# Token counting in the first pass: running sums of the routing masks on the vector engine, with two matmuls in place of five

A Trainium2 kernel in raw Bass, reviewed for correctness before it was run.

## The reference

~~~python
import numpy as np
import jax
import jax.numpy as jnp
def _softmax(x, axis=-1):
    return jax.nn.softmax(x, axis=axis)
def _gelu(x):
    return jax.nn.gelu(x, approximate=True)
def _silu(x):
    return jax.nn.silu(x)
def _sigmoid(x):
    return jax.nn.sigmoid(x)
def _layernorm(x, axis=-1, eps=1e-05):
    m = jnp.mean(x, axis=axis, keepdims=True)
    v = jnp.var(x, axis=axis, keepdims=True)
    return (x - m) / jnp.sqrt(v + eps)
def _scatter_add(tgt, idx, src, axis=0):
    return tgt.at[idx].add(src)
def _segment_sum(src, seg, n):
    return jax.ops.segment_sum(src, seg, n)
kernel_name = 'mk_sandwich_d1_jaxref_r4_2f2326'
def setup_inputs(seed: int=0):
    np.random.seed(seed)
    _w = jnp.asarray
    def _L0_attn_setup():
        import jax, jax.numpy as jnp
        import numpy as np
        from jax import lax
        SHIFT = 1
        GAMMA = 0.25
        def q_shift_1d(x, shift=SHIFT, gamma=GAMMA):
            B, T, C = x.shape
            c1 = int(C * gamma)
            c2 = int(C * gamma * 2)
            fwd = jnp.pad(x[:, :T - shift, :c1], ((0, 0), (shift, 0), (0, 0)))
            bwd = jnp.pad(x[:, shift:, c1:c2], ((0, 0), (0, shift), (0, 0)))
            return jnp.concatenate([fwd, bwd, x[:, :, c2:]], axis=-1)
        def wkv_scan(w, u, k, v):
            B, T, C = k.shape
            ew = jnp.exp(w)
            def step(carry, kv):
                a, b = carry
                kt, vt = kv
                eku = jnp.exp(u + kt)
                out = (a + eku * vt) / (b + eku)
                ek = jnp.exp(kt)
                return ((a * ew + ek * vt, b * ew + ek), out)
            k_t = jnp.moveaxis(k, 1, 0)
            v_t = jnp.moveaxis(v, 1, 0)
            init = (jnp.zeros((B, C), k.dtype), jnp.zeros((B, C), k.dtype))
            _, ys = lax.scan(step, init, (k_t, v_t))
            return jnp.moveaxis(ys, 0, 1)
        key = jax.random.key(seed)
        ks = jax.random.split(key, 10)
        B, T, C = (8, 1024, 256)
        s = 1.0 / np.sqrt(C)
        return {'x': jax.random.normal(ks[0], (B, T, C), jnp.float32), 'Wk': jax.random.normal(ks[1], (C, C), jnp.float32) * s, 'Wv': jax.random.normal(ks[2], (C, C), jnp.float32) * s, 'Wr': jax.random.normal(ks[3], (C, C), jnp.float32) * s, 'Wo': jax.random.normal(ks[4], (C, C), jnp.float32) * s, 'spatial_decay': jax.random.normal(ks[5], (C,), jnp.float32), 'spatial_first': jax.random.normal(ks[6], (C,), jnp.float32), 'mix_k': jax.random.uniform(ks[7], (C,), jnp.float32), 'mix_v': jax.random.uniform(ks[8], (C,), jnp.float32), 'mix_r': jax.random.uniform(ks[9], (C,), jnp.float32)}
    _L0_attn_in = _L0_attn_setup()
    def _L0_ffn_setup():
        import jax, jax.numpy as jnp
        import numpy as np
        DIM = 256
        INTER = 256
        E = 8
        TOPK = 2
        ROUTE_SCALE = 1.0
        SHARED_INTER = 512
        B, S = (4, 512)
        def _moe_forward(x, gate_w, gate_b, w1, b1, w3, b3, w2, b2, ws1, bs1, ws3, bs3, ws2, bs2):
            Bq, Sq, D = x.shape
            xt = x.reshape(-1, D)
            logits = (xt @ gate_w.T + gate_b).astype(jnp.float32)
            scores = jax.nn.softmax(logits, axis=-1)
            top_w, top_i = jax.lax.top_k(scores, TOPK)
            weights = (top_w * ROUTE_SCALE).astype(x.dtype)
            gate_dense = jnp.sum(jax.nn.one_hot(top_i, E, dtype=x.dtype) * weights[..., None], axis=1)
            def expert(w1e, b1e, w3e, b3e, w2e, b2e):
                h = jax.nn.silu(xt @ w1e.T + b1e) * (xt @ w3e.T + b3e)
                return h @ w2e.T + b2e
            outs = jax.vmap(expert)(w1, b1, w3, b3, w2, b2)
            y = jnp.einsum('etd,te->td', outs, gate_dense)
            z = jax.nn.silu(xt @ ws1.T + bs1) * (xt @ ws3.T + bs3) @ ws2.T + bs2
            return (y + z).reshape(Bq, Sq, D)
        key = jax.random.key(seed)
        ks = jax.random.split(key, 10)
        def w(k, shape, scale=0.02):
            return jax.random.normal(k, shape, jnp.float32) * scale
        return {'x': jax.random.normal(ks[0], (B, S, DIM), jnp.float32), 'gate_w': w(ks[1], (E, DIM)), 'gate_b': jnp.zeros((E,), jnp.float32), 'w1': w(ks[2], (E, INTER, DIM)), 'b1': jnp.zeros((E, INTER), jnp.float32), 'w3': w(ks[3], (E, INTER, DIM)), 'b3': jnp.zeros((E, INTER), jnp.float32), 'w2': w(ks[4], (E, DIM, INTER)), 'b2': jnp.zeros((E, DIM), jnp.float32), 'ws1': w(ks[5], (SHARED_INTER, DIM)), 'bs1': jnp.zeros((SHARED_INTER,), jnp.float32), 'ws3': w(ks[6], (SHARED_INTER, DIM)), 'bs3': jnp.zeros((SHARED_INTER,), jnp.float32), 'ws2': w(ks[7], (DIM, SHARED_INTER)), 'bs2': jnp.zeros((DIM,), jnp.float32)}
    _L0_ffn_in = _L0_ffn_setup()
    _d = {'L0_attn_x': _L0_attn_in['x'], 'L0_attn_Wk': _L0_attn_in['Wk'], 'L0_attn_Wv': _L0_attn_in['Wv'], 'L0_attn_Wr': _L0_attn_in['Wr'], 'L0_attn_Wo': _L0_attn_in['Wo'], 'L0_attn_spatial_decay': _L0_attn_in['spatial_decay'], 'L0_attn_spatial_first': _L0_attn_in['spatial_first'], 'L0_attn_mix_k': _L0_attn_in['mix_k'], 'L0_attn_mix_v': _L0_attn_in['mix_v'], 'L0_attn_mix_r': _L0_attn_in['mix_r'], 'L0_ffn_gate_w': _L0_ffn_in['gate_w'], 'L0_ffn_gate_b': _L0_ffn_in['gate_b'], 'L0_ffn_w1': _L0_ffn_in['w1'], 'L0_ffn_b1': _L0_ffn_in['b1'], 'L0_ffn_w3': _L0_ffn_in['w3'], 'L0_ffn_b3': _L0_ffn_in['b3'], 'L0_ffn_w2': _L0_ffn_in['w2'], 'L0_ffn_b2': _L0_ffn_in['b2'], 'L0_ffn_ws1': _L0_ffn_in['ws1'], 'L0_ffn_bs1': _L0_ffn_in['bs1'], 'L0_ffn_ws3': _L0_ffn_in['ws3'], 'L0_ffn_bs3': _L0_ffn_in['bs3'], 'L0_ffn_ws2': _L0_ffn_in['ws2'], 'L0_ffn_bs2': _L0_ffn_in['bs2']}
    _x0 = _d['L0_attn_x']
    _d['L0_attn_x'] = jax.random.normal(jax.random.fold_in(jax.random.key(seed), 1), (16, 512, 256), dtype=_x0.dtype)
    del _x0
    return _d
def reference(L0_attn_x, L0_attn_Wk, L0_attn_Wv, L0_attn_Wr, L0_attn_Wo, L0_attn_spatial_decay, L0_attn_spatial_first, L0_attn_mix_k, L0_attn_mix_v, L0_attn_mix_r, L0_ffn_gate_w, L0_ffn_gate_b, L0_ffn_w1, L0_ffn_b1, L0_ffn_w3, L0_ffn_b3, L0_ffn_w2, L0_ffn_b2, L0_ffn_ws1, L0_ffn_bs1, L0_ffn_ws3, L0_ffn_bs3, L0_ffn_ws2, L0_ffn_bs2):
    def _L0_attn_ref(x, Wk, Wv, Wr, Wo, spatial_decay, spatial_first, mix_k, mix_v, mix_r):
        import jax, jax.numpy as jnp
        import numpy as np
        from jax import lax
        SHIFT = 1
        GAMMA = 0.25
        def q_shift_1d(x, shift=SHIFT, gamma=GAMMA):
            B, T, C = x.shape
            c1 = int(C * gamma)
            c2 = int(C * gamma * 2)
            fwd = jnp.pad(x[:, :T - shift, :c1], ((0, 0), (shift, 0), (0, 0)))
            bwd = jnp.pad(x[:, shift:, c1:c2], ((0, 0), (0, shift), (0, 0)))
            return jnp.concatenate([fwd, bwd, x[:, :, c2:]], axis=-1)
        def wkv_scan(w, u, k, v):
            B, T, C = k.shape
            ew = jnp.exp(w)
            def step(carry, kv):
                a, b = carry
                kt, vt = kv
                eku = jnp.exp(u + kt)
                out = (a + eku * vt) / (b + eku)
                ek = jnp.exp(kt)
                return ((a * ew + ek * vt, b * ew + ek), out)
            k_t = jnp.moveaxis(k, 1, 0)
            v_t = jnp.moveaxis(v, 1, 0)
            init = (jnp.zeros((B, C), k.dtype), jnp.zeros((B, C), k.dtype))
            _, ys = lax.scan(step, init, (k_t, v_t))
            return jnp.moveaxis(ys, 0, 1)
        B, T, C = x.shape
        xx = q_shift_1d(x)
        xk = x * mix_k + xx * (1.0 - mix_k)
        xv = x * mix_v + xx * (1.0 - mix_v)
        xr = x * mix_r + xx * (1.0 - mix_r)
        k = jnp.einsum('btc,oc->bto', xk, Wk)
        v = jnp.einsum('btc,oc->bto', xv, Wv)
        r = jnp.einsum('btc,oc->bto', xr, Wr)
        sr = jax.nn.sigmoid(r)
        wkv_out = wkv_scan(spatial_decay / T, spatial_first / T, k, v)
        return jnp.einsum('btc,oc->bto', sr * wkv_out, Wo)
    def _L0_ffn_ref(x, gate_w, gate_b, w1, b1, w3, b3, w2, b2, ws1, bs1, ws3, bs3, ws2, bs2):
        import jax, jax.numpy as jnp
        import numpy as np
        DIM = 256
        INTER = 256
        E = 8
        TOPK = 2
        ROUTE_SCALE = 1.0
        SHARED_INTER = 512
        B, S = (4, 512)
        def _moe_forward(x, gate_w, gate_b, w1, b1, w3, b3, w2, b2, ws1, bs1, ws3, bs3, ws2, bs2):
            Bq, Sq, D = x.shape
            xt = x.reshape(-1, D)
            logits = (xt @ gate_w.T + gate_b).astype(jnp.float32)
            scores = jax.nn.softmax(logits, axis=-1)
            top_w, top_i = jax.lax.top_k(scores, TOPK)
            weights = (top_w * ROUTE_SCALE).astype(x.dtype)
            gate_dense = jnp.sum(jax.nn.one_hot(top_i, E, dtype=x.dtype) * weights[..., None], axis=1)
            def expert(w1e, b1e, w3e, b3e, w2e, b2e):
                h = jax.nn.silu(xt @ w1e.T + b1e) * (xt @ w3e.T + b3e)
                return h @ w2e.T + b2e
            outs = jax.vmap(expert)(w1, b1, w3, b3, w2, b2)
            y = jnp.einsum('etd,te->td', outs, gate_dense)
            z = jax.nn.silu(xt @ ws1.T + bs1) * (xt @ ws3.T + bs3) @ ws2.T + bs2
            return (y + z).reshape(Bq, Sq, D)
        return _moe_forward(x, gate_w, gate_b, w1, b1, w3, b3, w2, b2, ws1, bs1, ws3, bs3, ws2, bs2)
    x = L0_attn_x
    x = x + _layernorm(_L0_attn_ref(_layernorm(x, axis=-1), L0_attn_Wk, L0_attn_Wv, L0_attn_Wr, L0_attn_Wo, L0_attn_spatial_decay, L0_attn_spatial_first, L0_attn_mix_k, L0_attn_mix_v, L0_attn_mix_r), axis=-1)
    x = x + _layernorm(_L0_ffn_ref(_layernorm(x, axis=-1), L0_ffn_gate_w, L0_ffn_gate_b, L0_ffn_w1, L0_ffn_b1, L0_ffn_w3, L0_ffn_b3, L0_ffn_w2, L0_ffn_b2, L0_ffn_ws1, L0_ffn_bs1, L0_ffn_ws3, L0_ffn_bs3, L0_ffn_ws2, L0_ffn_bs2), axis=-1)
    return x
_drawn_inputs = setup_inputs
def setup_inputs(seed=0):
    import zlib
    import numpy as np
    out = dict(_drawn_inputs(seed))
    spreads = {'L0_ffn_gate_b': (0.0, 0.1),
     'L0_ffn_b1': (0.0, 0.8),
     'L0_ffn_b3': (0.0, 0.8),
     'L0_ffn_b2': (0.0, 0.1),
     'L0_ffn_bs1': (0.0, 0.1),
     'L0_ffn_bs3': (0.0, 0.1),
     'L0_ffn_bs2': (0.0, 0.1)}
    factors = {'L0_attn_spatial_first': 200.0}
    for name, (base, spread) in spreads.items():
        noise = np.random.default_rng([zlib.crc32(name.encode()), seed]).standard_normal(out[name].shape)
        drawn = base * np.exp(spread * noise) if base else spread * noise
        out[name] = jnp.asarray(drawn.astype(out[name].dtype))
    for name, factor in factors.items():
        out[name] = (out[name] * factor).astype(out[name].dtype)
    return out
~~~

## The kernel before

This version passed the check below.

Parts that the change does not touch are left out, as marked.

~~~python
from contextlib import ExitStack
import concourse.bass as bass
from concourse import mybir
F32 = mybir.dt.float32
F32R = mybir.dt.float32r
ALU = mybir.AluOpType
ACT = mybir.ActivationFunctionType
P = 128
EPS = 1e-5
NOBODY = 1e9
SLOT_TILE = 256
def inside(s, n):
    return not isinstance(s, int) or 0 <= s < n
def wait(eng, sem, count):
    if not isinstance(count, int) or count > 0:
        eng.wait_ge(sem, count)
def hold(pool, scratch, held, step, *waits):
    for sem, count in waits:
        wait(pool, sem, count)
    wait(pool, held, step)
    pool.tensor_tensor(scratch[:, 0:1], scratch[:, 1:2], scratch[:, 1:2], ALU.add).then_inc(held, 1)
SCALES = 2
EPSILON, MINUS_HALF, MINUS_ONE = range(3)
# ... lines 24 to 62 left out
def first_pass(nc, x, attn_w, mix, decay, first, ident, tri, ones, ffn_w, shared_biases, gate_w, gate_b, experts,
               region_start, numbers, limits, tile_slots, land_base, expert_w, w_split, gates, count, tile_of, x1_dram,
               shared_y, slots_x, expert_biases, eye, own_rows, own_s, early):
    SEQS, T, C = x.shape
    SUBS = T // P
    ROW = slots_x.shape[1]
    CC = C // P
    SHIFTED = C // 4
    Q = shared_biases.shape[2]
    E = gate_w.shape[2]
    TILES = tile_slots.shape[1]
    LIMITS = limits.shape[1]
    REGION = slots_x.shape[0] // (E + 1)
    TILE = SUBS * P
    HALF_W = expert_w.shape[1] // SEQS
    W_ALL = w_split.shape[1] // E
    W13, W2 = 4 * HALF_W // 3, 2 * HALF_W // 3
    PART = W13 // 2
    assert W13 - HALF_W < PART < HALF_W
    assert SEQS == 2 * E and W_ALL % 2 == 0
    assert CC == 2 and SUBS == 4 and 2 * SHIFTED == P and T == 512 and SEQS % 2 == 0 and Q == 4
    K, V, R = range(3)
    HERE, SHIFT, REST = range(3)
    with ExitStack() as ctx:
        def sb(name, shape, dt=F32):
            return ctx.enter_context(nc.sbuf_tensor(f"f_{name}", shape, dt))
        def psum(name, shape):
            return ctx.enter_context(nc.psum_tensor(f"f_{name}", shape, F32))
        def sem(name):
            return ctx.enter_context(nc.semaphore(f"f_{name}"))
        def in_w_room(p, at, n):
            return early["w_room"][p][:, at:at + n]
        KVR_COLS, WO_COLS = 9 * C, CC * C
        TAIL = KVR_COLS + WO_COLS
        w_hi, w_lo = (in_w_room(p, 0, KVR_COLS).rearrange("p (w a n) -> p w a n", w=3, a=3) for p in range(2))
        wo_hi, wo_lo = (in_w_room(p, KVR_COLS, WO_COLS).rearrange("p (a n) -> p a n", a=CC) for p in range(2))
        w13 = {h: sb(f"w13_{h}", [P, 2, CC, Q * P], F32R) for h in ("hi", "lo")}
        w2 = {h: sb(f"w2_{h}", [P, Q, C], F32R) for h in ("hi", "lo")}
        gw_both = in_w_room(1, TAIL, 2 * CC * E).rearrange("p (a n) -> p a n", a=CC)
        gw = {"hi": gw_both[:, :, 0:E], "lo": gw_both[:, :, E:2 * E]}
        bias = sb("bias", [P, 2, Q])
# ... lines 104 to 155 left out
        x1 = [x1_room[:, p, :, :] for p in range(2)]
        xf = [sb(f"xf{p}", [P, SUBS, ROW]) for p in range(2)]
        f_hi = [sb(f"f_hi{p}", [P, CC, T], F32R) for p in range(2)]
        f_lo = [sb(f"f_lo{p}", [P, CC, T], F32R) for p in range(2)]
        h_room = sb("h_room", [P, Q + 2, T])
        h, act_h = [h_room[:, q, :] for q in range(Q)], [h_room[:, Q + p, :] for p in range(2)]
        h_hi = sb("h_hi", [P, Q, T], F32R)
        h_lo = sb("h_lo", [P, Q, T], F32R)
        late_xf = early["rows_room"][:, 0:SUBS * ROW].rearrange("p (j c) -> p j c", c=ROW)
        y = early["shared_y"]
        tri_s, ones_s = (in_w_room(0, TAIL + n * P, P) for n in range(2))
        lg = sb("lg", [P, SUBS, E])
        best = sb("best", [P, SUBS, 8])
        best_at = sb("best_at", [P, SUBS, 8], mybir.dt.uint32)
        chosen_no = sb("chosen_no", [P, SUBS, 2])
        chosen = sb("chosen", [P, SUBS, 2, E])
        below = sb("below", [P, SUBS, E])
        prob = sb("prob", [P, SUBS, E])
        prob_sum = sb("prob_sum", [P, SUBS])
        gate_of = sb("gate_of", [P, SUBS, 2])
        weighed = sb("weighed", [P, SUBS, 2, E])
        mask = in_w_room(1, TAIL + 2 * CC * E, (2 * SUBS + 1) * E).rearrange("p (j e) -> p j e", e=E)
        pos = sb("pos", [P, SUBS, E])
        picked = sb("picked", [P, SUBS, 2, E])
        slot = sb("slot", [P, SUBS, 2])
        at = [sb(f"at{p}", [P, SUBS, 2], mybir.dt.uint32) for p in range(2)]
        PAIR, FEW = SLOT_TILE // P, 32
        spare_row = den[0][:, 0:4 * PAIR].rearrange("p (a j) -> p a j", j=PAIR)
        spare_at = sb("spare_at", [P, 4, PAIR], mybir.dt.uint32)
        warm = sb("warm", [P, 2])
        W13_COLS, FFN_COLS = 2 * CC * Q * P, 3 * CC * Q * P
        w_all = x1_room[:, :, :, :].rearrange("p a b n -> p (a b n)").rearrange("p (w c n) -> p w c n", w=4, c=CC)
        w_mixed = exps_room[:, :, :].rearrange("p a n -> p (a n)")[:, 0:9 * C].rearrange("p (w a n) -> p w a n", w=3, a=3)
        ffn_raw = h_room[:, :, :].rearrange("p a n -> p (a n)")
        gw_raw = lg[:, 0:CC, :]
        mix_c, unmix, both = (best[:, n, 0:3 * CC].rearrange("p (w c) -> p w c", w=3) for n in range(3))
        assert FFN_COLS == (Q + 2) * T and W13_COLS + Q * C == FFN_COLS
        nobody = x_in[1][:, :, :].rearrange("p j c -> p (j c)")[:, SUBS * C - ROW:].rearrange("p (j c) -> p j c", c=ROW)
        free_slot = sb("free_slot", [1, E], mybir.dt.int32)
        tokens_of = sb("tokens_of", [P, E])
        over = xn[:, :, :].rearrange("p j c -> p (j c)")[:, SUBS * C - E * LIMITS:].rearrange("p (e n) -> p e n", e=E)
        assert TILES * E + max(E * LIMITS, ROW) <= SUBS * C
        used = sb("used", [P, E])
        ends = sb("ends", [P, E + 1])
# ... lines 200 to 224 left out
        logits_ps = shared_ps[:, 0:SUBS * 2 * E].rearrange("p (j e) -> p j e", e=2 * E)
        before_ps = shared_ps[:, 0:(SUBS + 1) * E].rearrange("p (j e) -> p j e", e=E)
        consts_done = sem("consts_done")
        zs_cleared = sem("zs_cleared")
# ... lines 229 to 295 left out
        CONSTS = 12
        TABLE_STEPS = 16
        RANK_STEPS, PLACE_STEPS = 5, 6
        block = ctx.enter_context(nc.Block())
        LOOP = (4, SEQS - 2)
        THIRD, SECOND, LAST = SEQS - 3, SEQS - 2, SEQS - 1
        f_ps = (k_ps, r_ps)
        late_y_ps = [bank[:, :].rearrange("p (j n) -> p j n", n=C) for bank in (shared_ps, k_ps)]
        late_logits_ps = v_ps[:, 0:SUBS * 2 * E].rearrange("p (j e) -> p j e", e=2 * E)
        late_before_ps = v_ps[:, 0:(SUBS + 1) * E].rearrange("p (j e) -> p j e", e=E)
        def late_h_ps(q):
            return (turn_ps[:, 0, :], turn_ps[:, 1, :]) if q % 2 else (h1_ps[:, :], h3_ps[:, :])
        def late_h(s, q):
            if s == LAST:
                return z_hi[:, q, :] if q < CC else g_hi[:, q - CC, :]
            return h_hi[:, q, :]
        def late_h_low(s, q):
            if s == LAST:
                return z_lo[:, q, :] if q < CC else g_lo[:, q - CC, :]
            return h_lo[:, q, :]
        def late_y(s, half):
            return x_res[1][:, half * 2:half * 2 + 2, :] if s == SECOND else y[half][:, :, :]
        def xf_of(s, p):
            return late_xf if isinstance(s, int) and s == LAST else xf[p]
        def words(ap):
            return ap.bitcast(F32)
        def flat(w):
            return w.rearrange("p a b n -> p (a b n)") if len(w.shape) == 4 else w.rearrange("p a n -> p (a n)")
        @block.sync
        def _(sp):
# ... lines 326 to 363 left out
            def body(i, par):
# ... lines 365 to 387 left out
                if inside(i, SEQS):
                    half = i % 2 if isinstance(i, int) else par
                    sp.wait_ge(w_lo_ready, i + 1)
                    for low, words in ((0, w_high[:, :].bitcast(F32)), (1, w_raw[:, :])):
                        if half == 0:
                            at = i * (W_ALL // 2) + low * PART
                            sp.dma_start(w_split[:, bass.ds(at, PART)], words[:, 0:PART]).then_inc(w_stored, 16)
                            sp.dma_start(w_split[:, bass.ds(at + 2 * PART, HALF_W - PART)], words[:, PART:])\
                                .then_inc(w_stored, 16)
                        else:
                            at = (i - 1) * (W_ALL // 2)
                            sp.dma_start(w_split[:, bass.ds(at + (1 + low) * PART + HALF_W, W13 - HALF_W)],
                                         words[:, 0:W13 - HALF_W]).then_inc(w_stored, 16)
                            sp.dma_start(w_split[:, bass.ds(at + 2 * W13 + 4 + low * W2, W2)], words[:, W13 - HALF_W:])\
                                .then_inc(w_stored, 16)
                n = i + 1
# ... lines 404 to 413 left out
            def late_store_y(s, half):
                sp.wait_ge(y_read, 2 * s + half + 1)
                at = (s * 2 + half) * (T // 2)
                sp.dma_start(by_tiles(shared_y[bass.ds(at, T // 2), :]), late_y(s, half))\
                    .then_inc(late_y_stored if s == SECOND else y_stored[half], 16)
            late_store_y(SECOND, 0)
            def first_rows(n):
                load_rows(sp, tile_of, slots_x, n, early["rows"][n], early["rows_loaded"][n])
            def first_weights(n):
                load_weights(sp, tile_of, w_split, n, W_ALL, *early["weights"][n])
            sp.wait_ge(tiling, TABLE_STEPS)
            sp.wait_ge(w_stored, 64 * SEQS)
# ... lines 426 to 447 left out
        def _(pe):
            pe.wait_ge(first_consts_in, 16 * 3)
            def turn(s):
                if not inside(s, SEQS):
                    return
                pe.wait_ge(xn_ready, s + 1)
                wait(pe, on_ready, min(s - 1, SEQS) if isinstance(s, int) else s - 1)
                for c in range(CC):
                    for j in range(SUBS):
# ... lines 457 to 482 left out
            def project(s):
# ... lines 484 to 486 left out
                if isinstance(s, int) and s == 0:
                    pe.wait_ge(wo_lo_ready, 1)
                wait(pe, zlo_ready, min(s + 2, SEQS) if isinstance(s, int) else s + 2)
                if not (isinstance(s, int) and s == LAST):
                    wait(pe, flo_ready, 2 * s)
# ... lines 492 to 503 left out
                for c in range(CC):
                    for j in range(SUBS):
                        last = pe.transpose(turn_ps[:, c, j * P:(j + 1) * P], xf[p][:, j, c * P:(c + 1) * P], eye[:, :])
                    last.then_inc(f_turned, 1)
            def route(s, p):
                if not inside(s, SEQS):
                    return
                pe.wait_ge(flo_ready, 2 * s + 2)
                wait(pe, counts_read, s)
                wait(pe, y_read, 2 * s - 2)
                if isinstance(s, int) and s == 0:
                    pe.wait_ge(gw_lo_ready, 1)
                for j in range(SUBS):
                    for n, (a, c, cols) in enumerate(((f_hi, 0, 2 * E), (f_lo, 0, E), (f_lo, 1, E), (f_hi, 1, 2 * E))):
                        last = pe.matmul(logits_ps[:, j, 0:cols], a[p][:, c, j * P:(j + 1) * P], gw_both[:, c, 0:cols],
                                         start=(n == 0), stop=(n == 3))
                last.then_inc(logits_done, 1)
            def count_tokens(s):
                if not inside(s, SEQS):
                    return
                pe.wait_ge(mask_ready, s + 1)
                for back in range(SUBS + 1):
                    last = pe.matmul(before_ps, (ones_s if back else tri_s)[:, :], mask[:, SUBS - back:2 * SUBS + 1 - back, :],
                                     start=(back == 0), stop=(back == SUBS))
                last.then_inc(counted, 1)
            def inner(s, p, q):
                if not inside(s, SEQS):
                    return
                if q == 0:
                    pe.wait_ge(flo_ready, 2 * s + 2)
                    if isinstance(s, int) and s == 0:
                        pe.wait_ge(w13_lo_ready, 1)
                for which, out, read in ((0, h1_ps, silu_ready), (1, h3_ps, h_ready)):
                    wait(pe, read, s * Q + q)
                    n = 0
                    for c in range(CC):
                        for a, b in ((w13["hi"], f_hi), (w13["hi"], f_lo), (w13["lo"], f_hi)):
                            last = pe.matmul(out[:, :], a[:, which, c, q * P:(q + 1) * P], b[p][:, c, :],
                                             start=(n == 0), stop=(n == 5))
                            n += 1
                last.then_inc(inner_done, 1)
            def outer(s, half):
                if not inside(s, SEQS):
                    return
                if half == 0:
                    pe.wait_ge(first_hlo_ready, (s + 1) * 2)
                    pe.wait_ge(hlo_ready, (s + 1) * 2)
                    if isinstance(s, int) and s == 0:
                        pe.wait_ge(w2_lo_ready, 1)
                    pe.wait_ge(counts_read, min(s + 2, SEQS) if isinstance(s, int) else s + 2)
                else:
                    pe.wait_ge(y_read, 2 * s + 1)
                for j in range(SUBS // 2):
# ... lines 557 to 566 left out
                pe.wait_ge(exps_ready, 6 * SEQS)
                if s == LAST:
                    pe.wait_ge(flo_ready, 2 * s)
                for c in range(CC):
                    for j in range(SUBS):
                        last = pe.transpose(f_ps[c][:, j * P:(j + 1) * P], xf_of(s, s % 2)[:, j, c * P:(c + 1) * P],
                                            eye[:, :])
                    last.then_inc(f_turned, 1)
            def late_route(s):
                pe.wait_ge(flo_ready, 2 * s + 2)
                pe.wait_ge(ekv_ready, 2 * SEQS)
                if s == LAST:
                    pe.wait_ge(counts_read, s)
                p = s % 2
                for j in range(SUBS):
                    for n, (a, c, cols) in enumerate(((f_hi, 0, 2 * E), (f_lo, 0, E), (f_lo, 1, E), (f_hi, 1, 2 * E))):
                        last = pe.matmul(late_logits_ps[:, j, 0:cols], a[p][:, c, j * P:(j + 1) * P], gw_both[:, c, 0:cols],
                                         start=(n == 0), stop=(n == 3))
                last.then_inc(logits_done, 1)
            def late_count(s):
                pe.wait_ge(mask_ready, s + 1)
                for back in range(SUBS + 1):
                    last = pe.matmul(late_before_ps, (ones_s if back else tri_s)[:, :],
                                     mask[:, SUBS - back:2 * SUBS + 1 - back, :], start=(back == 0), stop=(back == SUBS))
                last.then_inc(counted, 1)
            def late_inner(s, q):
                at = s * Q + q
                pe.wait_ge(flo_ready, 2 * s + 2)
                if s == SECOND and q == 1:
                    pe.wait_ge(on_ready, SEQS)
                for which, out, read in ((0, late_h_ps(q)[0], silu_ready), (1, late_h_ps(q)[1], h_ready)):
                    pe.wait_ge(read, at if (s, q) == (SECOND, 0) else at - 1)
                    n = 0
                    for c in range(CC):
                        for a, b in ((w13["hi"], f_hi), (w13["hi"], f_lo), (w13["lo"], f_hi)):
                            last = pe.matmul(out, a[:, which, c, q * P:(q + 1) * P], b[s % 2][:, c, :],
                                             start=(n == 0), stop=(n == 5))
                            n += 1
                last.then_inc(inner_done, 1)
            def late_outer(s, half):
                if s == THIRD:
                    pe.wait_ge(first_hlo_ready, (s + 1) * 2)
                    pe.wait_ge(hlo_ready, (s + 1) * 2)
                    pe.wait_ge(y_read, 2 * s + half)
                    out = y_ps
                else:
                    pe.wait_ge(late_hlo_ready, (s + 1 - SECOND) * Q)
                    if s == LAST or half == 0:
                        pe.wait_ge(y_read, 2 * s if s == SECOND else 2 * s - 1 + half)
                    out = late_y_ps[half]
                for j in range(SUBS // 2):
# ... lines 618 to 683 left out
        def _(act):
# ... lines 685 to 749 left out
            def normalise_x1(s, p):
                if not inside(s, SEQS):
                    return
                if isinstance(s, int) and s == LAST:
                    act.wait_ge(den_ready, 2 * SEQS)
                else:
                    wait(act, sent[p], landed(s - 2, p, 2 * SUBS))
                wait(act, f_turned, 2 * s - 2)
# ... lines 758 to 825 left out
            def late_h_high(s, q):
                act.wait_ge(h_ready, s * Q + q + 1)
                if s == LAST:
                    act.wait_ge(kvr_done, 2 * SEQS)
                    act.wait_ge(o_done, SEQS)
                else:
                    act.wait_ge(y_done, 2 * s)
                act.activation(late_h(s, q), h[q][:, :], ACT.Copy).then_inc(hhi_ready, 1)
            def late_read_y(s, half):
                act.wait_ge(y_done, 2 * s + half + 1)
                if s == SECOND:
                    act.wait_ge(x1_ready, SEQS)
                else:
                    act.wait_ge(y_stored[half], 16 * SECOND)
                act.activation(late_y(s, half), late_y_ps[half], ACT.Copy).then_inc(y_read, 1)
# ... lines 841 to 924 left out
            high_w(1)
            normalise_o(0, 0)
            g_high(1, 0)
            high(2)
            exps(1, 1)
            numerator(1, 1)
            normalise_x1(0, 0)
            f_high(0, 0, 0)
            f_high(0, 0, 1)
            g_high(1, 1)
            steps(act, body, 2, *LOOP, LAST)
            finish()
        @block.vector
        def _(dve):
            dve.memset(zs_hi[0:SHIFTED, 0:1].bitcast(F32), 0.0)
            dve.memset(zs_hi[SHIFTED:P, T - 1:T].bitcast(F32), 0.0)
            dve.memset(zs_lo[0:SHIFTED, 0:1].bitcast(F32), 0.0)
            dve.memset(zs_lo[SHIFTED:P, T - 1:T].bitcast(F32), 0.0)
            for c in range(CC):
                dve.memset(a_sum[c][:, 0:1], 0.0)
                last = dve.memset(b_sum[c][:, 0:1], 0.0)
            dve.memset(mask[:, :, :].bitcast(F32), 0.0)
            last.then_inc(zs_cleared, 1)
            dve.memset(gates[:, :, E:E + 1], 1.0)
            def moments(k, s, p, src):
                for j in range(SUBS):
                    last = dve.bn_stats(stats[k][p][:, j, :], src[:, j, :])
                last.then_inc(stats_taken[k], 1)
                dve.wait_ge(stats_taken[k], s + 1)
                wait(dve, rstd_ready[k], s - 1)
            def aggregate(k, s, p):
                if not inside(s, SEQS):
                    return
                for j in range(SUBS):
                    last = dve.bn_aggr(totals[k][p][:, j, :], stats[k][p][:, j, :])
                last.then_inc(stats_ready[k], 1)
            def moments_x(s, p):
                if inside(s, SEQS):
                    dve.wait_ge(x_loaded[p], landed(s, p))
                    moments(LN_X, s, p, x_in[p])
            def low(s):
                if inside(s, SEQS):
                    dve.wait_ge(zhi_ready, s + 1)
# ... lines 968 to 1012 left out
            def product(s, q):
# ... lines 1014 to 1016 left out
                if q < 2:
                    wait(dve, first_hlo_ready, (s - 1) * 2 + q + 1)
                else:
                    wait(dve, hlo_ready, (s - 1) * 2 + q - 1)
                dve.scalar_tensor_tensor(out=h[q][:, :], in0=h3_ps[:, :], scalar=bias[:, 1, q:q + 1],
# ... lines 1022 to 1041 left out
                dve.tensor_tensor(shift[:, 0:1], lg[:, 0, 0:1], logits[:, 0, 0:1], ALU.add)
            def rank_experts(s):
                if not inside(s, SEQS):
                    return
                def then(ins, n):
                    ins.then_inc(ranking, 1)
                    dve.wait_ge(ranking, s * RANK_STEPS + n)
                for j in range(SUBS):
                    last = dve.max(best[:, j, :], lg[:, j, :])
                then(last, 3)
                wait(dve, prob_ready, s)
                dve.tensor_tensor(below[:, :, :], best[:, :, :], best[:, :, 0:1].to_broadcast([P, SUBS, E]),
                                  ALU.subtract).then_inc(below_ready, 1)
                for j in range(SUBS):
                    last = dve.max_index(best_at[:, j, :], best[:, j, :], lg[:, j, :])
                then(last, 4)
                then(dve.tensor_copy(chosen_no[:, :, :], best_at[:, :, 0:2]), 5)
                dve.tensor_tensor(chosen[:, :, :, :], expert_s[:, None, None, :].to_broadcast([P, SUBS, 2, E]),
                                  chosen_no[:, :, :, None].to_broadcast([P, SUBS, 2, E]), ALU.is_equal)\
                    .then_inc(chosen_ready, 1)
                dve.wait_ge(chosen_ready, s + 1)
                dve.tensor_tensor(mask[:, SUBS:2 * SUBS, :], chosen[:, :, 0, :], chosen[:, :, 1, :], ALU.add)\
                    .then_inc(mask_ready, 1)
            def read_counts(s, before=before_ps):
                if not inside(s, SEQS):
                    return
                dve.wait_ge(counted, s + 1)
                dve.tensor_tensor(pos[:, :, :], before[:, 0:SUBS, :], by_rows(count, E), ALU.add).then_inc(placing, 1)
                dve.wait_ge(prob_ready, s + 1)
                dve.tensor_reduce(prob_sum[:, :], prob[:, :, :], mybir.AxisListType.X, ALU.add).then_inc(placing, 1)
                dve.wait_ge(placing, s * PLACE_STEPS + 2)
                dve.tensor_tensor(count[:, :], count[:, :], before[:, SUBS, :], ALU.add).then_inc(counts_read, 1)
            def place(s, p):
                if not inside(s, SEQS):
                    return
                tiles = bass.ds(s * SUBS, SUBS)
                def then(ins, n):
                    ins.then_inc(placing, 1)
                    dve.wait_ge(placing, s * PLACE_STEPS + n)
                dve.tensor_tensor(picked[:, :, :, :], chosen[:, :, :, :],
                                  pos[:, :, None, :].to_broadcast([P, SUBS, 2, E]), ALU.mult)
                then(dve.reciprocal(gate_of[:, :, 0], prob_sum[:, :]), 3)
                dve.tensor_reduce(slot[:, :, :], picked[:, :, :, :], mybir.AxisListType.X, ALU.add)
                then(dve.tensor_tensor(gate_of[:, :, 1], prob[:, :, 1], gate_of[:, :, 0], ALU.mult), 4)
                then(dve.tensor_tensor(weighed[:, :, :, :], chosen[:, :, :, :],
                                       gate_of[:, :, :, None].to_broadcast([P, SUBS, 2, E]), ALU.mult), 5)
                wait(dve, sent[p], landed(s - 2, p, 2 * SUBS))
# ... lines 1089 to 1110 left out
            def expert_ends():
                def then(ins):
                    done[0] += 1
                    ins.then_inc(tiling, 1)
# ... lines 1115 to 1119 left out
                dve.memset(one[:, :], 1.0)
                then(dve.tensor_tensor(tokens_of[:, :], count[:, :], region_s[:, :], ALU.subtract))
                then(dve.tensor_tensor(over[:, :, :], tokens_of[:, :, None].to_broadcast([P, E, LIMITS]),
                                       limits_s[:, None, :].to_broadcast([P, E, LIMITS]), ALU.is_gt))
                then(dve.tensor_reduce(used[:, :], over[:, :, :], mybir.AxisListType.X, ALU.add))
                then(dve.tensor_scalar(used[:, :], used[:, :], float(SLOT_TILE), None, ALU.mult))
                then(dve.tensor_tensor_scan(ends[:, 1:E + 1], one[:, :].to_broadcast([P, E]), used[:, :], 0.0, ALU.mult,
                                            ALU.add))
            def tile_bounds():
                def then(ins):
                    done[0] += 1
                    ins.then_inc(tiling, 1)
                    dve.wait_ge(tiling, done[0])
                slots_at = tile_no[:, :, None].to_broadcast([P, TILES, E])
                dve.tensor_tensor(began[:, :, :], slots_at, ends[:, None, 0:E].to_broadcast([P, TILES, E]), ALU.is_ge)
                then(dve.tensor_tensor(ended[:, :, :], slots_at, ends[:, None, 1:E + 1].to_broadcast([P, TILES, E]),
                                       ALU.is_ge))
                then(dve.tensor_tensor(at_tile[:, :, :], began[:, :, :], ended[:, :, :], ALU.subtract))
                then(dve.tensor_tensor(shift[:, :], region_s[:, :], ends[:, 0:E], ALU.subtract))
                then(dve.tensor_tensor(began[:, :, :], shift[:, None, :].to_broadcast([P, TILES, E]),
                                       tile_no[:, :, None].to_broadcast([P, TILES, E]), ALU.add))
                then(dve.tensor_tensor(at_tile[:, :, :], at_tile[:, :, :], began[:, :, :], ALU.mult))
            def tile_tables():
                def then(ins):
                    done[0] += 1
                    ins.then_inc(tiling, 1)
                    dve.wait_ge(tiling, done[0])
                dve.tensor_reduce(number[:, :], at_tile[:, :, :], mybir.AxisListType.X, ALU.add)
                then(dve.tensor_scalar(unused[:, :], ended[:, :, E - 1], float(E * REGION), None, ALU.mult))
                then(dve.tensor_tensor(tile_of["start"][:, :], number[:, :], unused[:, :], ALU.add))
                then(dve.tensor_reduce(number[:, :], ended[:, :, :], mybir.AxisListType.X, ALU.add))
                then(dve.tensor_scalar(expert_no[:, :], number[0:1, :], float(E - 1), None, ALU.min))
                dve.tensor_copy(tile_of["slot"][:, :], tile_of["start"][0:1, :])
                dve.tensor_copy(tile_of["expert"][:, :], expert_no[:, :])
# ... lines 1154 to 1156 left out
                dve.tensor_copy(tile_of["land"][:, 0:1], land_s[:, 0:1])
                then(dve.tensor_tensor(same_as[:, 1:TILES], expert_no[:, 1:TILES], expert_no[:, 0:TILES - 1],
                                       ALU.is_equal))
                then(dve.scalar_tensor_tensor(out=tile_of["land"][:, 1:TILES], in0=same_as[:, 1:TILES],
                                              scalar=-16.0 * (SLOT_TILE // P), in1=land_s[:, 1:TILES], op0=ALU.mult,
                                              op1=ALU.add))
                assert done[0] == TABLE_STEPS
            def body(i, par):
                product(i - 3, 3)
# ... lines 1166 to 1199 left out
            def late_product(s, q):
                dve.wait_ge(silu_ready, s * Q + q + 1)
                if s == SECOND:
                    dve.wait_ge(*((first_hlo_ready, (s - 1) * 2 + q + 1) if q < 2 else (hlo_ready, (s - 1) * 2 + q - 1)))
                else:
                    dve.wait_ge(late_hlo_ready, q + 1)
                dve.scalar_tensor_tensor(out=h[q][:, :], in0=late_h_ps(q)[1], scalar=bias[:, 1, q:q + 1],
# ... lines 1207 to 1211 left out
            def finish():
# ... lines 1213 to 1245 left out
                rank_experts(SECOND)
                read_counts(SECOND, late_before_ps)
                place(SECOND, 0)
                low_w(LAST)
# ... lines 1250 to 1263 left out
                late_low_h(SECOND, 3)
                read_counts(LAST, late_before_ps)
                place(LAST, 1)
                expert_ends()
# ... lines 1268 to 1282 left out
            def low_part(part):
                dve.wait_ge(whi_ready, (HERE, REST, SHIFT).index(part) + 1)
                dve.tensor_tensor(w_lo[:, :, part, :], w_mixed[:, :, part, :], words(w_hi[:, :, part, :]), ALU.subtract)\
                    .then_inc(wlo_ready, 1)
            dve.wait_ge(mix_in, 16)
# ... lines 1288 to 1305 left out
            dve.wait_ge(wo_hi_ready, 1)
            dve.tensor_tensor(wo_lo[:, :, :], w_all[:, 3, :, :], words(wo_hi[:, :, :]), ALU.subtract).then_inc(wo_lo_ready, 1)
            dve.wait_ge(ffn_hi_ready, 1)
            dve.tensor_tensor(flat(w13["lo"][:, :, :, :]), ffn_raw[:, 0:W13_COLS], words(flat(w13["hi"][:, :, :, :])),
# ... lines 1310 to 1345 left out
        def _(pool):
# ... lines 1347 to 1455 left out
            pool.wait_ge(ffn_hi_ready, 3)
            pool.tensor_tensor(gw["lo"], gw_raw, words(gw["hi"]), ALU.subtract).then_inc(gw_lo_ready, 1)
            pool.tensor_tensor(flat(w2["lo"][:, :, :]), ffn_raw[:, W13_COLS:], words(flat(w2["hi"][:, :, :])),
                               ALU.subtract).then_inc(w2_lo_ready, 1)
# ... lines 1460 to 1473 left out
def expert_tiles(nc, tiles, parts, slots, dst, weights, own_s, out_biases, tile_of, gates, ahead, early):
    C = dst.shape[1]
    ROW = slots.shape[1]
    CC, SUBS = C // P, SLOT_TILE // P
    T = SUBS * P
    INNER = parts * P
    W13, W2 = 2 * CC * INNER, parts * C
    PART = W13 // parts
    W_ALL = 2 * (W13 + W2) + 2 * parts
    E = weights.shape[1] // W_ALL
    G = E + 1
    TOKENS = dst.shape[0] - 2 * T
    with ExitStack() as ctx:
        def sb(label, shape, dt=F32):
            return ctx.enter_context(nc.sbuf_tensor(f"e_{label}", shape, dt))
        def psum(label, shape):
            return ctx.enter_context(nc.psum_tensor(f"e_{label}", shape, F32))
        def sem(label):
            return ctx.enter_context(nc.semaphore(f"e_{label}"))
# ... lines 1493 to 1538 left out
        LOOP = (4, 4 * ((tiles - 4) // 4))
        HI, LO = range(2)
        BEGUN = 16 * SUBS
        def y_landed(s, p):
            return BEGUN + landed_of_four(s, p, SUBS)
        def words(ap):
            return ap.bitcast(F32)
        def w13(p, q, part):
# ... lines 1547 to 1561 left out
        def _(sp):
# ... lines 1563 to 1570 left out
            def body(i, par):
                if isinstance(i, int) and i == 0:
                    sp.dma_start(b_raw[:, :], out_biases).then_inc(b_in, 16)
                if isinstance(i, int) and i == 3:
                    sp.wait_ge(b_split, 2)
                    for rows, low in ((slice(G, 2 * G), words(ahead["b_out"][0:G, :])), (slice(2 * G, 3 * G), words(b_low[:, :]))):
                        sp.dma_start(words(ahead["b_out"][rows, :]), low).then_inc(ahead["b_ready"], 16)
                load_x(i + 4, par)
                n = i + 2
# ... lines 1580 to 1663 left out
        def _(dve):
# ... lines 1665 to 1696 left out
            def read_rows(s, p):
                if not inside(s, tiles):
                    return
                def then(ins, n):
                    ins.then_inc(rows_ordered, 1)
                    dve.wait_ge(rows_ordered, s * 2 + n)
# ... lines 1703 to 1710 left out
            def split_biases():
# ... lines 1712 to 1714 left out
                dve.wait_ge(b_split, 1)
                dve.tensor_tensor(b_low[:, :], b_raw[:, :], words(b_hi), ALU.subtract).then_inc(b_split, 1)
            def split_gates():
                g_hi, g_lo, again = (ahead["gates"][:, :, n * G:(n + 1) * G] for n in range(3))
# ... lines 1719 to 1758 left out
def combine(nc, acc_dram, x1_dram, ahead, out):
    C = acc_dram.shape[1]
    SUBS = 4
    T = SUBS * P
    tiles = out.shape[0] // T
    gates = ahead["gates"]
    G = gates.shape[2]
    DEPTH = 4
    with ExitStack() as ctx:
        def sb(label, shape, dt=F32):
            return ctx.enter_context(nc.sbuf_tensor(f"c_{label}", shape, dt))
        def sem(label):
            return ctx.enter_context(nc.semaphore(f"c_{label}"))
# ... lines 1772 to 1784 left out
        gt_ps = [ctx.enter_context(nc.psum_tensor(f"c_gt_ps{p}", [P, T], F32)) for p in range(2)]
        b_ps = [ctx.enter_context(nc.psum_tensor(f"c_b_ps{p}", [P, SUBS, C], F32)) for p in range(2)]
# ... lines 1787 to 1908 left out
def sandwich(nc, x, attn_w, mix, decay, first, ident, tri, ones, limits, experts, region_start, tile_slots, land_base, own_rows,
             ffn_w, expert_biases, shared_biases, gate_w, gate_b, out_biases, numbers, out):
    B, T, C = x.shape
    TOKENS = B * T
    E = gate_w.shape[2]
    EXPERT_W = 6 * C * (C // P) // 2
    W_ALL = 2 * EXPERT_W + 4
    TILES = (2 * TOKENS + E * (SLOT_TILE - 1)) // SLOT_TILE
    assert TILES == tile_slots.shape[1]
    COLS = ffn_w.shape[1]
    x1_dram = nc.dram_tensor("x1_dram", (B, T, C), F32, kind="Internal").ap()
    slots_x = nc.dram_tensor("slots_x", ((E + 1) * (TOKENS + T), C + 4), F32, kind="Internal").ap()
    sum_y = nc.dram_tensor("sum_y", (TOKENS + 2 * SLOT_TILE, C), F32, kind="Internal").ap()
    w_split = nc.dram_tensor("w_split", (P, E * W_ALL), F32, kind="Internal").ap()
    tokens = "b t c -> (b t) c"
    with ExitStack() as ctx:
        def sb(label, shape, dt=F32):
            return ctx.enter_context(nc.sbuf_tensor(label, shape, dt))
        NT = TOKENS // P
# ... lines 1928 to 1937 left out
        def sem(label):
            return ctx.enter_context(nc.semaphore(label))
# ... lines 1940 to 1954 left out
        ahead = {"eye": eye, "b_out": sb("c_b_out", [3 * (E + 1), C], F32R),
                 "gates": sb("c_gates", [P, NT, 3 * (E + 1)], F32R), "b_ready": ctx.enter_context(nc.semaphore("c_b_ready"))}
        expert_tiles(nc, TILES, 2, slots_x, sum_y, w_split, own_s, out_biases, tile_of, gates, ahead, early)
        combine(nc, sum_y, x1_dram.rearrange(tokens), ahead, out.rearrange(tokens))
def kernel(**inputs):
# ... lines 1960 to 2004 left out
    for name in arrays:
        a = arrays[name] = _np.ascontiguousarray(arrays[name])
        args[name] = nc.dram_tensor(name, a.shape, _mybir.dt.from_np(a.dtype), kind="ExternalInput").ap()
    args["out"] = nc.dram_tensor("out", arrays["x"].shape, _mybir.dt.float32, kind="ExternalOutput").ap()
# ... lines 2009 to 2012 left out
~~~

## The change

The rank of each token within its expert needs a count over the 128 rows of its own subtile plus the full counts of all earlier subtiles. Instead of one triangular matmul and four shifted all-ones matmuls, the vector engine now builds the exclusive running sum of the masks in two doubling steps (`in_pairs`, then `so_far`). The tensor engine then needs one matmul with `tri_s` and one with `ones_s`. The three padded arrays share one zeroed strip of the weight room.

~~~diff
--- before.py
+++ after.py
@@ -173,9 +173,12 @@
         prob = sb("prob", [P, SUBS, E])
         prob_sum = sb("prob_sum", [P, SUBS])
         gate_of = sb("gate_of", [P, SUBS, 2])
         weighed = sb("weighed", [P, SUBS, 2, E])
-        mask = in_w_room(1, TAIL + 2 * CC * E, (2 * SUBS + 1) * E).rearrange("p (j e) -> p j e", e=E)
+        LANES = SUBS + 2
+        lanes = in_w_room(1, TAIL + 2 * CC * E, 3 * LANES * E).rearrange("p (a j e) -> p a j e", a=3, e=E)
+        mask, in_pairs, so_far = (lanes[:, n, :, :] for n in range(3))
+        assert TAIL + 2 * CC * E + 3 * LANES * E <= W_ALL
         pos = sb("pos", [P, SUBS, E])
         picked = sb("picked", [P, SUBS, 2, E])
         slot = sb("slot", [P, SUBS, 2])
         at = [sb(f"at{p}", [P, SUBS, 2], mybir.dt.uint32) for p in range(2)]
@@ -521,11 +524,10 @@
             def count_tokens(s):
                 if not inside(s, SEQS):
                     return
                 pe.wait_ge(mask_ready, s + 1)
-                for back in range(SUBS + 1):
-                    last = pe.matmul(before_ps, (ones_s if back else tri_s)[:, :], mask[:, SUBS - back:2 * SUBS + 1 - back, :],
-                                     start=(back == 0), stop=(back == SUBS))
+                pe.matmul(before_ps, tri_s[:, :], mask[:, 1:SUBS + 2, :], start=True, stop=False)
+                last = pe.matmul(before_ps, ones_s[:, :], so_far[:, 1:SUBS + 2, :], start=False, stop=True)
                 last.then_inc(counted, 1)
             def inner(s, p, q):
                 if not inside(s, SEQS):
                     return
@@ -584,11 +586,10 @@
                                          start=(n == 0), stop=(n == 3))
                 last.then_inc(logits_done, 1)
             def late_count(s):
                 pe.wait_ge(mask_ready, s + 1)
-                for back in range(SUBS + 1):
-                    last = pe.matmul(late_before_ps, (ones_s if back else tri_s)[:, :],
-                                     mask[:, SUBS - back:2 * SUBS + 1 - back, :], start=(back == 0), stop=(back == SUBS))
+                pe.matmul(late_before_ps, tri_s[:, :], mask[:, 1:SUBS + 2, :], start=True, stop=False)
+                last = pe.matmul(late_before_ps, ones_s[:, :], so_far[:, 1:SUBS + 2, :], start=False, stop=True)
                 last.then_inc(counted, 1)
             def late_inner(s, q):
                 at = s * Q + q
                 pe.wait_ge(flo_ready, 2 * s + 2)
@@ -942,9 +943,9 @@
             dve.memset(zs_lo[SHIFTED:P, T - 1:T].bitcast(F32), 0.0)
             for c in range(CC):
                 dve.memset(a_sum[c][:, 0:1], 0.0)
                 last = dve.memset(b_sum[c][:, 0:1], 0.0)
-            dve.memset(mask[:, :, :].bitcast(F32), 0.0)
+            dve.memset(lanes[:, :, :, :].bitcast(F32), 0.0)
             last.then_inc(zs_cleared, 1)
             dve.memset(gates[:, :, E:E + 1], 1.0)
             def moments(k, s, p, src):
                 for j in range(SUBS):
@@ -1059,9 +1060,11 @@
                 dve.tensor_tensor(chosen[:, :, :, :], expert_s[:, None, None, :].to_broadcast([P, SUBS, 2, E]),
                                   chosen_no[:, :, :, None].to_broadcast([P, SUBS, 2, E]), ALU.is_equal)\
                     .then_inc(chosen_ready, 1)
                 dve.wait_ge(chosen_ready, s + 1)
-                dve.tensor_tensor(mask[:, SUBS:2 * SUBS, :], chosen[:, :, 0, :], chosen[:, :, 1, :], ALU.add)\
+                then(dve.tensor_tensor(mask[:, 1:SUBS + 1, :], chosen[:, :, 0, :], chosen[:, :, 1, :], ALU.add), 6)
+                then(dve.tensor_tensor(in_pairs[:, 2:SUBS + 2, :], words(mask[:, 1:SUBS + 1, :]), words(mask[:, 0:SUBS, :]), ALU.add), 7)
+                dve.tensor_tensor(so_far[:, 2:SUBS + 2, :], words(in_pairs[:, 2:SUBS + 2, :]), words(in_pairs[:, 0:SUBS, :]), ALU.add)\
                     .then_inc(mask_ready, 1)
             def read_counts(s, before=before_ps):
                 if not inside(s, SEQS):
                     return
~~~

## The check

The check is the build for the chip, then a run in the instruction-level simulator with its race detector on. The run must end, and the outputs must be finite and agree with the reference within bounds. The ways it can end:

A. it passes
B. a data race: two accesses to the same memory (SBUF, PSUM or DRAM) that nothing orders, a PSUM bank conflict among them
C. a semaphore race: a wait that different increments can meet, or an increment or clear that is not ordered with a wait and can change what the wait sees
D. deadlock or hang: instructions wait on each other for ever, whether the build finds the cycle, the simulator stops, or the run times out
E. NaN or inf turns up in an output or on the way
F. wrong values: finite, but they differ from the reference by more than the check allows
G. a read of memory that was never written or still holds another tile's data, or an access out of bounds
H. the build refuses the kernel: no space, an operand or instruction that the hardware rules do not allow, or a check of the builder such as low-precision accumulation
I. the chip stops the program with an error

## The review, before the run

**Algebra.** `mask` now has six lanes: lane 0 is zero, lanes 1 to 4 hold m0..m3, and lane 5 is zero.
- `in_pairs[2:6]` becomes m0, m0+m1, m1+m2, m2+m3. Lanes 0 and 1 stay zero.
- `so_far[2:6]` becomes m0, m0+m1, m0+m1+m2, m0+..+m3, and lane 1 stays zero.
- `mask[:, 1:6]` against `tri_s` plus `so_far[:, 1:6]` against `ones_s` equals the old five-matmul sum, including the total in column 4. The values are integers up to 4, so F32R loses nothing.

**Space.** TAIL = 2304 + 512 = 2816. Adding 32 for `gw_both` and 3·6·8 = 144 for the strip gives 2992, and W_ALL = 3076, so the assert holds. No visible user of room 1 overlaps the longer strip, although some declarations are left out.

**Uninitialised reads.** The memset now covers all of `lanes`, so the padding lanes are zero. It comes early in DVE program order, with many semaphore waits before first use.

**PSUM.** The group opens with `start=True` over the same 40 columns that the second matmul adds to. The waits around the bank are unchanged.

**Reuse of the lanes.** `read_counts(s)` waits `counted >= s + 1` before `rank_experts(s + 1)` rewrites the lanes. `mask_ready` is still raised once per sequence, now by the last of the three writes. `first_weights` waits for `tiling`, which follows the last count.

**The `ranking` semaphore.** This is the place that deserves the least trust. `then` in `rank_experts` does `ins.then_inc(ranking, 1)` followed by `dve.wait_ge(ranking, s * RANK_STEPS + n)`. Before the change, the steps visible here were 3, 4 and 5. Steps 1 and 2 evidently sit in the left-out logits code, so five increments matched `RANK_STEPS, PLACE_STEPS = 5, 6`.

The change adds steps 6 and 7 to the same semaphore. No hunk touches the `RANK_STEPS` line, so the stride stays 5 while each sequence raises seven.

- s = 0: the increments end at 7 and the waits run up to 7. All are exact.
- s = 1: the semaphore starts at 7. Step 1 raises it to 8 but waits for 6; step 2 raises it to 9 but waits for 7. Both waits pass at once.
- s = 1, step 3: the `dve.max` into `best` raises it to 10, and the wait asks for 8, which step 1 already supplies. The subtraction into `below` then reads `best` with nothing ordering it after the write.
- s = 1, step 4: `max_index` raises 11 and the wait asks for 9. The `tensor_copy` reads `best_at` unordered.
- s = 1, step 6: the `mask` write raises 13 and the wait asks for 11. The `in_pairs` add reads `mask` unordered.
- s = 1, step 7: it raises 14 and the wait asks for 12, so `so_far` reads `in_pairs` unordered.
- The slack is 2s. From s = 4 on, every wait is already met before its sequence starts.

No other wait closes these pairs. `wait(dve, prob_ready, s)` concerns an earlier sequence. `chosen_ready` has its own exact count but covers only what precedes `chosen`.

The Trainium skill's "VectorE: DVE Perf Modes" page says that the drain between Vector instructions does not make a same-engine read-after-write safe, and that a semaphore is one cure. The kernel follows this everywhere with its own-engine waits, so the detector should treat these pairs as unordered.

**Kind of failure.** The visible `ranking` increments come from one in-order engine, so value 8 always means the same increment. That makes this a data race in SBUF and not an ambiguous semaphore. No wait asks for more than is raised, so nothing hangs. If the simulator executes DVE work in order, the numbers could still come out right, which leaves the detector to report it.

A 5%, B 86%, C 5%, D 1%, E 0%, F 1%, G 1%, H 1%, I 0%.

Forecast: B

## The result

The version failed with a data race.

~~~text
RaceCondition: Single-core race (core 0)
READ(f_lg) without proper synchronization with prior op WRITE(f_lg) which is DVE instruction #196, but this READ is only synchronized with DVE instructions through #195.
Prior Instruction I-3792 : DVE TensorTensor wait:S[f_ranking]>=6 out=[dt.float32@f_lg_set:[[32, 128], [1, 32]]] in=[dt.float32@f_lg_set:[[32, 128], [1, 32]], dt.float32@f_shared_ps_set+8:[[512, 128], [16, 4], [1, 8]]] op=AluOpType.add  update:S[f_ranking]++1
Current Instruction I-3794 : DVE TensorTensor wait:S[f_ranking]>=7 out=[dt.float32@f_shift_set:[[8, 128], [1, 1]]] in=[dt.float32@f_lg_set:[[32, 128], [1, 1]], dt.float32@f_shared_ps_set:[[512, 128], [1, 1]]] op=AluOpType.add 
~~~

## The repair

A later version passed the same check. Against the failing version:

~~~diff
--- before.py
+++ after.py
@@ -292,19 +292,19 @@
         counts_read = sem("counts_read")
         placing = sem("placing")
         at_ready = sem("at_ready")
         numbered = sem("numbered")
         scratch_ready = sem("scratch_ready")
         held = sem("held")
         sent = [sem(f"sent{p}") for p in range(2)]
         CONSTS = 12
         TABLE_STEPS = 16
-        RANK_STEPS, PLACE_STEPS = 5, 6
+        RANK_STEPS, PLACE_STEPS = 7, 6
         block = ctx.enter_context(nc.Block())
         LOOP = (4, SEQS - 2)
         THIRD, SECOND, LAST = SEQS - 3, SEQS - 2, SEQS - 1
         f_ps = (k_ps, r_ps)
         late_y_ps = [bank[:, :].rearrange("p (j n) -> p j n", n=C) for bank in (shared_ps, k_ps)]
         late_logits_ps = v_ps[:, 0:SUBS * 2 * E].rearrange("p (j e) -> p j e", e=2 * E)
         late_before_ps = v_ps[:, 0:(SUBS + 1) * E].rearrange("p (j e) -> p j e", e=E)
         def late_h_ps(q):
             return (turn_ps[:, 0, :], turn_ps[:, 1, :]) if q % 2 else (h1_ps[:, :], h3_ps[:, :])
~~~

## Why

**The fault.** `rank_experts` chains DVE steps through one semaphore. Its `then` does `ins.then_inc(ranking, 1)` and then `dve.wait_ge(ranking, s * RANK_STEPS + n)`. The formula is right only if each sequence raises `ranking` exactly `RANK_STEPS` times.

Before the change the steps ran to 5, and `RANK_STEPS, PLACE_STEPS = 5, 6` agreed. The change sends two more instructions through `then`, with n = 6 (the `mask` add) and n = 7 (the `in_pairs` add). The stride was left at 5. Each sequence now raises seven, while each next sequence starts its targets only five higher.

**The arithmetic of the message.**
- For s = 0 the targets are 1 to 7 and the semaphore ends at 7. Every wait is exact.
- For s = 1 the targets start at 5 + 1 = 6 and 5 + 2 = 7, but the semaphore already stands at 7.

The tool shows these two values. The prior instruction carries `wait:S[f_ranking]>=6`, adds `f_lg` and `f_shared_ps` into `f_lg`, and raises `ranking`. The current one carries `wait:S[f_ranking]>=7` and reads `f_lg`.

Targets 6 and 7 could only be s = 0 with n = 6, 7 or s = 1 with n = 1, 2. With s = 0 the instruction after the wait for 6 would be the `in_pairs` add. The operands here are the logits, so the trip is s = 1.

The write of `f_lg` is step 2 of s = 1 and lifts the semaphore from 8 to 9. The wait meant to cover it asks for 7, which the last `ranking` increment of s = 0 already gave. The reader, `dve.tensor_tensor(shift[:, 0:1], lg[:, 0, 0:1], logits[:, 0, 0:1], ALU.add)`, therefore has no order after DVE instruction #196.

The calls for steps 1 and 2 are among the lines left out. That they use the same formula is inferred from the targets shown.

**The repair.** It changes one line: `RANK_STEPS, PLACE_STEPS = 7, 6`. For sequence s the semaphore now starts at 7s, step n raises it to 7s + n, and the wait asks for 7s + n. Only that step's own increment can meet it.

This cures the fault. It restores the waits in every sequence instead of hiding one pair, and the later version passed the check.

`PLACE_STEPS` stays at 6 and has no part in this. Neither do the six-lane layout, the wider memset or the two-matmul count, which the repair leaves alone. The repaired run therefore also supports the new counting algebra.

**Not settled.** The message does not say what orders the reader through #195. It also does not show what step 1 writes, or why no pair with that step was reported first. The later unordered pairs, such as `best` into `below` and `mask` into `in_pairs`, follow from the same arithmetic, but the printed message reports the `lg` pair alone.

## On a chip

Probably harmful: the Trainium skill's "VectorE: DVE Perf Modes" page reports stale reads measured on trn2 between consecutive DVE operations with no semaphore; one intervening DVE operation removed them in those measurements. Pairs such as the last `dve.max` into `best` followed directly by the subtraction into `below` have that shape from s = 1 on. Whether the reported read of `lg` would itself come out stale, or matter to the output, is not shown.

## The review in hindsight

The review was right. The deciding step was counting increments against the stride: "the stride stays 5 while each sequence raises seven", after seeing that no hunk touches the `RANK_STEPS` line.

It then worked s = 1 with numbers: "step 2 raises it to 9 but waits for 7. Both waits pass at once." The tool's targets of 6 and 7 are those two waits. Its reason for choosing a data race over an ambiguous semaphore, that all visible increments come from one in-order engine, also held.

The pairs it spelled out begin with step 3 and `best`. The pair reported first is one step earlier, on `lg`. The reading instruction was visible as the last line before `def rank_experts`, so the `lg` pair could have been listed too, although the calls for steps 1 and 2 are left out. This does not change the cause or the letter.

## What to carry to other kernels

When a change adds an increment to a semaphore whose targets have the form `s * STEPS + n`, recount the increments per trip and compare them with `STEPS`. With s = 0 the stride drops out, so the first trip cannot show a wrong stride; work the second trip with numbers. If a trip raises more than the stride, waits of later trips can be met by an earlier increment and then do not order the step they were written for. Dependent consecutive instructions on the vector engine still need those waits: the race detector rejected such a DVE pair here, and the skill page reports stale reads on the chip.
